# Per-tile quad loop of the graph-attention stage: how the first quad of a tile is told apart from the later ones

A Trainium2 kernel in raw Bass, reviewed for correctness before it was run.

## The reference

~~~python
import numpy as np
import jax
import jax.numpy as jnp
def _softmax(x, axis=-1):
    return jax.nn.softmax(x, axis=axis)
def _gelu(x):
    return jax.nn.gelu(x, approximate=True)
def _silu(x):
    return jax.nn.silu(x)
def _sigmoid(x):
    return jax.nn.sigmoid(x)
def _layernorm(x, axis=-1, eps=1e-05):
    m = jnp.mean(x, axis=axis, keepdims=True)
    v = jnp.var(x, axis=axis, keepdims=True)
    return (x - m) / jnp.sqrt(v + eps)
def _scatter_add(tgt, idx, src, axis=0):
    return tgt.at[idx].add(src)
def _segment_sum(src, seg, n):
    return jax.ops.segment_sum(src, seg, n)
kernel_name = 'mk_gnn_preln_d2_gnn_r16_5cc7c0'
def setup_inputs(seed: int=0):
    np.random.seed(seed)
    _w = jnp.asarray
    def _rec_inputs():
        import jax
        import jax.numpy as jnp
        _gk = jax.random.key(seed)
        x = -0.0001394 + 0.9999 * jax.random.normal(jax.random.fold_in(_gk, 1), (3125, 768), jnp.float32)
        src = jax.random.randint(jax.random.fold_in(_gk, 2), (50000,), 0, 3125, jnp.int32)
        dst = jax.random.randint(jax.random.fold_in(_gk, 3), (50000,), 0, 3125, jnp.int32)
        _o = jnp.argsort(dst, stable=True)
        src = src[_o]
        dst = dst[_o]
        return (x, src, dst)
    x, src, dst = _rec_inputs()
    def _L0_gnn_setup():
        import jax, jax.numpy as jnp
        import numpy as np
        N_NODES = 3125
        def gcn_conv(x, edge_index, W, b, n_nodes):
            src = edge_index[0]
            dst = edge_index[1]
            loop = jnp.arange(n_nodes, dtype=src.dtype)
            src = jnp.concatenate([src, loop])
            dst = jnp.concatenate([dst, loop])
            deg = jax.ops.segment_sum(jnp.ones(src.shape, x.dtype), dst, num_segments=n_nodes)
            dinv = jnp.where(deg > 0, jax.lax.rsqrt(deg), jnp.zeros_like(deg))
            norm = dinv[src] * dinv[dst]
            h = x @ W.T
            msg = h[src] * norm[:, None]
            out = jax.ops.segment_sum(msg, dst, num_segments=n_nodes)
            return out + b
        key = jax.random.key(seed)
        k1, k2, k3, k4 = jax.random.split(key, 4)
        d = 768
        n_edges = 12500
        s = 1.0 / np.sqrt(d)
        return {'x': jax.random.normal(k1, (N_NODES, d), dtype=jnp.float32), 'edge_index': jax.random.randint(k2, (2, n_edges), 0, N_NODES, dtype=jnp.int64), 'W1': jax.random.normal(k3, (d, d), dtype=jnp.float32) * s, 'b1': jnp.zeros((d,), jnp.float32), 'W2': jax.random.normal(k4, (d, d), dtype=jnp.float32) * s, 'b2': jnp.zeros((d,), jnp.float32)}
    _L0_gnn_all = _L0_gnn_setup()
    _L0_gnn_in = {k: v for k, v in _L0_gnn_all.items() if k in ('W1', 'b1', 'W2', 'b2')}
    del _L0_gnn_all
    def _L1_gnn_setup():
        import jax, jax.numpy as jnp
        import numpy as np
        N = 3125
        E = 15625
        H = 12
        D = 64
        NEG_SLOPE = 0.2
        key = jax.random.key(seed)
        k1, k2, k3, k4, k5, k6, k7 = jax.random.split(key, 7)
        h = jax.random.normal(k1, (N, H * D), dtype=jnp.float32)
        src = jnp.concatenate([jnp.arange(N, dtype=jnp.int32), jax.random.randint(k2, (E - N,), 0, N, dtype=jnp.int32)])
        dst = jnp.concatenate([jnp.arange(N, dtype=jnp.int32), jax.random.randint(k3, (E - N,), 0, N, dtype=jnp.int32)])
        xav = 1.414 / np.sqrt(D)
        W_fc = jax.random.normal(k4, (D, D), dtype=jnp.float32) * xav
        attn_l = jax.random.normal(k5, (H, D), dtype=jnp.float32) * 0.15
        attn_r = jax.random.normal(k6, (H, D), dtype=jnp.float32) * 0.15
        W_res = jax.random.normal(k7, (D, D), dtype=jnp.float32) * xav
        return {'h': h, 'W_fc': W_fc, 'attn_l': attn_l, 'attn_r': attn_r, 'W_res': W_res, 'src': src, 'dst': dst}
    _L1_gnn_all = _L1_gnn_setup()
    _L1_gnn_in = {k: v for k, v in _L1_gnn_all.items() if k in ('W_fc', 'attn_l', 'attn_r', 'W_res')}
    del _L1_gnn_all
    return {'x': x, 'src': src, 'dst': dst, 'L0_gnn_W1': _L0_gnn_in['W1'], 'L0_gnn_b1': _L0_gnn_in['b1'], 'L0_gnn_W2': _L0_gnn_in['W2'], 'L0_gnn_b2': _L0_gnn_in['b2'], 'L1_gnn_W_fc': _L1_gnn_in['W_fc'], 'L1_gnn_attn_l': _L1_gnn_in['attn_l'], 'L1_gnn_attn_r': _L1_gnn_in['attn_r'], 'L1_gnn_W_res': _L1_gnn_in['W_res']}
def reference(x, src, dst, L0_gnn_W1, L0_gnn_b1, L0_gnn_W2, L0_gnn_b2, L1_gnn_W_fc, L1_gnn_attn_l, L1_gnn_attn_r, L1_gnn_W_res):
    import jax
    import jax.numpy as jnp
    def _L0_gnn_ref(x, edge_index, W1, b1, W2, b2):
        import jax, jax.numpy as jnp
        import numpy as np
        N_NODES = 3125
        def gcn_conv(x, edge_index, W, b, n_nodes):
            src = edge_index[0]
            dst = edge_index[1]
            loop = jnp.arange(n_nodes, dtype=src.dtype)
            src = jnp.concatenate([src, loop])
            dst = jnp.concatenate([dst, loop])
            deg = jax.ops.segment_sum(jnp.ones(src.shape, x.dtype), dst, num_segments=n_nodes)
            dinv = jnp.where(deg > 0, jax.lax.rsqrt(deg), jnp.zeros_like(deg))
            norm = dinv[src] * dinv[dst]
            h = x @ W.T
            msg = h[src] * norm[:, None]
            out = jax.ops.segment_sum(msg, dst, num_segments=n_nodes)
            return out + b
        h = gcn_conv(x, edge_index, W1, b1, N_NODES)
        h = jax.nn.relu(h)
        out = gcn_conv(h, edge_index, W2, b2, N_NODES)
        return out
    def _L1_gnn_ref(h, W_fc, attn_l, attn_r, W_res, src, dst):
        import jax, jax.numpy as jnp
        import numpy as np
        N = 3125
        E = 15625
        H = 12
        D = 64
        NEG_SLOPE = 0.2
        n = h.shape[0]
        hh = h.reshape(n, H, D)
        ft = jnp.einsum('nhd,ed->nhe', hh, W_fc)
        a1 = jnp.einsum('nhd,hd->nh', ft, attn_l)
        a2 = jnp.einsum('nhd,hd->nh', ft, attn_r)
        e = jax.nn.leaky_relu(a1[src] + a2[dst], negative_slope=NEG_SLOPE)
        m = jax.ops.segment_max(e, dst, num_segments=n)
        ee = jnp.exp(e - m[dst])
        denom = jax.ops.segment_sum(ee, dst, num_segments=n)
        alpha = ee / denom[dst]
        agg = jax.ops.segment_sum(alpha[:, :, None] * ft[src], dst, num_segments=n)
        res = jnp.einsum('nhd,ed->nhe', hh, W_res)
        return jax.nn.relu((res + agg).reshape(n, H * D))
    edge_index = jnp.stack([src, dst])
    h = jnp.maximum(_layernorm(x, axis=-1), 0.0)
    x = x + _L0_gnn_ref(h, edge_index, L0_gnn_W1, L0_gnn_b1, L0_gnn_W2, L0_gnn_b2)
    h = jnp.maximum(_layernorm(x, axis=-1), 0.0)
    x = x + _L1_gnn_ref(h, L1_gnn_W_fc, L1_gnn_attn_l, L1_gnn_attn_r, L1_gnn_W_res, src, dst)
    return x
_drawn_inputs = setup_inputs
def setup_inputs(seed=0):
    import zlib
    import numpy as np
    out = dict(_drawn_inputs(seed))
    spreads = {'L0_gnn_b1': (0.0, 0.1), 'L0_gnn_b2': (0.0, 0.1)}
    factors = {}
    for name, (base, spread) in spreads.items():
        noise = np.random.default_rng([zlib.crc32(name.encode()), seed]).standard_normal(out[name].shape)
        drawn = base * np.exp(spread * noise) if base else spread * noise
        out[name] = jnp.asarray(drawn.astype(out[name].dtype))
    for name, factor in factors.items():
        out[name] = (out[name] * factor).astype(out[name].dtype)
    return out
~~~

## The kernel before

This version failed with a data race:

~~~text
RaceCondition: Single-core race (core 0)
WRITE(z) without proper synchronization with prior op READ(z) which is Activation instruction #357, but this WRITE is only synchronized with Activation instructions through #356.
Prior Instruction I-4438 : ACT Activation wait:S[s_diff]>=R[Activation_tmp_4413] out=[dt.float32@top_g_set:[[641, 48], [1, 64]]] in=[dt.float32@z_set+577:[[641, 48], [1, 64]], 0, 1, 0] func=ActivationFunctionType.Exp 
Current Instruction I-4537 : ACT Activation wait:S[s_exp]>=R[Activation_tmp_4516] out=[dt.float32@z_set+1:[[641, 48], [1, 640]]] in=[dt.float32@ps_s_set+320:[[1024, 48], [1, 640]], 0, 0.2, 0] func=ActivationFunctionType.Copy  update:S[s_low]++1
~~~

Parts that the change does not touch are left out, as marked.

~~~python
from contextlib import ExitStack
import concourse.bass as bass
from concourse import mybir
F32 = mybir.dt.float32
BF16 = mybir.dt.bfloat16
I32 = mybir.dt.int32
ALU = mybir.AluOpType
ACT = mybir.ActivationFunctionType
ds = bass.ds
P = 128
N = 3125
D = 768
E = 50000
H = 12
DH = D // H
NT = -(-N // P)
LAST = N - (NT - 1) * P
KB = D // P
HALVES = [(0, 512), (512, D - 512)]
EPS = 1e-5
SLOPE = 0.2
BIG = 3.0e38
PH = P // 2
HSTEP = 14
HCOLS = -(-(-(-E // P)) // (2 * HSTEP)) * 2 * HSTEP
HFULL = E // P
HREST = E - HFULL * P
XG = 5
PACK = 400
SHIFT = 12
UD = 32
US = P // UD
CPU = 4
UC = CPU + 1
HX = P // 2
CAP = CPU * P + HX
QC = US * CPU + US // 2
QH = QC // 2
QB = 6
QCAP = 120
KMAX = E // CAP + 2
QMAX = NT + E // CAP
UR = QB * US * UC
GB = D // US
OUT = 8192
TABLE = QC + US * UC // 2
FRONT = P
TAIL = 640
UH = US * H
WIN = CAP + HX
FH = DH + 1
FROW = H * FH + H
HG = H // US
assert N <= 1 << SHIFT and OUT > N and UR <= P and QCAP % (2 * QB) == 0 and QCAP > QMAX and QCAP * US <= 512
assert HCOLS % (2 * HSTEP) == 0 and NT % XG == 0 and E % PACK == 0 and E // PACK <= P
def gnn_kernel(nc, x, src, dst, w1t, b1, w2t, b2, wfc, wfct, attn_lt, attn_rt, wrest, out):
    ctx = ExitStack()
    def sb(stack, name, shape, dt=F32):
        return stack.enter_context(nc.sbuf_tensor(name, shape, dt))
    def pb(stack, name, cols=512, dt=F32):
        return stack.enter_context(nc.psum_tensor(name, [P, cols], dt))
    def sem(stack, name):
        return stack.enter_context(nc.semaphore(name))
# ... lines 64 to 70 left out
    with ctx:
        table1 = nc.dram_tensor("table1", (NT * P, D), F32).ap()
        table2 = nc.dram_tensor("table2", (NT * P, D), F32).ap()
        table3 = nc.dram_tensor("table3", (NT * P, FROW), F32).ap()
        res_table = nc.dram_tensor("res_table", (NT * P, D), F32).ap()
        packed = nc.dram_tensor("packed", (FRONT + E + TAIL,), F32).ap()
        same_table = nc.dram_tensor("same_table", (QCAP, US, UC * P), BF16).ap()
        unit_table = nc.dram_tensor("unit_table", (P, QCAP, TABLE), I32).ap()
# ... lines 79 to 92 left out
        with ExitStack() as st:
# ... lines 94 to 178 left out
            FILL = 4
            POOL = 6
            CONST = 13
            with nc.Block() as block:
                @block.sync
                def _(eng):
# ... lines 185 to 198 left out
                    eng.dma_start(packed[FRONT:FRONT + E].rearrange("(p c) -> p c", c=PACK), pack_f[:, :]).then_inc(u_stored, 16)
                    with eng.Fori(0, NT) as j:
                        eng.wait_ge(s_row, j + 1)
                        eng.dma_start(by_tile(table1)[:, ds(j, 1), :], nodes[:, ds(j, 1), :]).then_inc(s_st, 16)
# ... lines 203 to 208 left out
                def _(eng):
# ... lines 210 to 248 left out
                    pairs = eng.value_load(pairs_i[0:1, 0:1], min_val=1, max_val=QCAP // (2 * QB))
                    with eng.Fori(0, pairs) as i:
                        for k in range(2):
                            eng.wait_ge(u_done[k], i + 1)
# ... lines 253 to 259 left out
                def _(eng):
# ... lines 261 to 268 left out
                    eng.scalar_tensor_tensor(out=pack_f[:, :], in0=pack_d[:, :], scalar=float(1 << SHIFT), in1=pack_s[:, :], op0=ALU.mult, op1=ALU.add).then_inc(u_packed, 1)
                    with eng.Fori(0, HCOLS // HSTEP // 2) as i:
                        for par in range(2):
                            eng.wait_ge(s_hdone, i * 2 + par + 1)
# ... lines 273 to 328 left out
                    eng.sem_inc(u_dec, 1)
                    with eng.Fori(0, pairs) as i:
                        for k in range(2):
                            q0 = i * (2 * QB) + k * QB
# ... lines 333 to 361 left out
                def _(eng):
# ... lines 363 to 365 left out
                    eng.matmul(ps_h[:, 0:NT], zeros_b[:, :], zeros_b[:, 0:NT], start=True, stop=True).then_inc(s_hdone, 1)
                    with eng.Fori(0, HCOLS // HSTEP // 2) as i:
                        for par in range(2):
                            eng.wait_ge(s_lo, (i * 2 + par) * 2 + 2)
                            for k in range(HSTEP):
                                for u in range(2):
                                    last = eng.matmul(ps_h[u * PH:(u + 1) * PH, 0:NT], lo_hot[:, par, k, :], hi_hot[:, par, k, :].rearrange("p (t u) -> p t u", u=2)[:, :, u],
                                                      start=False, stop=True, skip_group_check=True)
                            last.then_inc(s_hdone, 1)
                    eng.matmul(ps_h[:, 0:NT], zeros_b[:, :], zeros_b[:, 0:NT], start=False, stop=True,
                               skip_group_check=True).then_inc(s_hdone, 1)
                    eng.wait_ge(s_counts, 1)
# ... lines 378 to 384 left out
                    eng.matmul(ps_left[:, 0:QCAP * US], ones[0:NT, :], own_rest[:, :, :].rearrange("p q s -> p (q s)"), start=True, stop=True)
                    eng.matmul(ps_c[0:UR, 128:128 + QCAP // QB], offs[:, :, :, :].rearrange("p q s c -> p (q s c)"), ones[0:NT, 0:QCAP // QB], start=True, stop=False, skip_group_check=True)
                    for b in range(QCAP // QB):
                        last = eng.matmul(ps_c[0:UR, 128 + b:129 + b], own_first[:, b * QB:(b + 1) * QB, :, :].rearrange("p q s c -> p (q s c)"),
                                          ones[0:NT, 0:1], start=False, stop=True, skip_group_check=True)
                    last.then_inc(u_pe, 1)
                    eng.wait_ge(u_step, 5)
                    pairs = eng.value_load(pairs_i[0:1, 0:1], min_val=1, max_val=QCAP // (2 * QB))
                    with eng.Fori(0, pairs) as i:
                        for k in range(2):
                            eng.wait_ge(u_rows[k], i * 16 + 16)
                            eng.transpose(ps_cols[k][:, 0:UR], rows[:, k, 1:P + 1], ident[0:UR, 0:UR]).then_inc(u_cols[k], 1)
                @block.scalar
                def _(eng):
# ... lines 399 to 404 left out
                    eng.wait_ge(s_scale, 1)
                    with eng.Fori(0, NT) as j:
                        eng.activation(nodes[:, ds(j, 1), :], nodes[:, ds(j, 1), :], ACT.Relu, bias=bi[:, ds(j, 1)],
                                       scale=sc[:, ds(j, 1)]).then_inc(s_row, 1)
        def staged(eng, lag, step):
            assert (NT - lag) % 2 == 0
            for j in range(lag):
                step(j, j % 2)
            with eng.Fori(0, (NT - lag) // 2) as i:
                for b in range(2):
                    step(i * 2 + lag + b, (lag + b) % 2)
            for j in range(NT, NT + lag):
                step(j, j % 2)
        def has(j, back):
            return not isinstance(j, int) or 0 <= j - back < NT
        def quads_of(eng, j, body):
            first = eng.value_load(qptr[0:1, ds(j, 1)], min_val=0, max_val=QMAX - 1)
            end = eng.value_load(qptr[0:1, ds(j + 1, 1)], min_val=1, max_val=QMAX)
            with eng.Fori(first, end) as q:
                body(q)
            return end
        def convolution(tag, table, wt, bias, first):
            with ExitStack() as st:
                ring = sb(st, f"ring{tag}", [P, QC, D])
                hot = [sb(st, f"hot{t}{tag}", [P, 2 * UC, UD]) for t in range(2)]
# ... lines 430 to 455 left out
                def block_of(par, s, g):
                    c0 = (s // 2) * 512 + (s % 2) * GB
                    return ps_sum[par][g * UD:(g + 1) * UD, c0:c0 + GB]
                with nc.Block() as block:
                    @block.gpsimd
                    def _(eng):
                        total = eng.value_load(qptr[0:1, NT:NT + 1], min_val=1, max_val=QMAX)
                        for t in range(2):
                            eng.wait_ge(cleared[t], 1)
                        with eng.Fori(0, total) as q:
                            for t in range(2):
                                eng.wait_ge(slot_ready[t], q + 1)
                                for u in range(2):
                                    eng.wait_ge(unit_done[t * 2 + u], q + 1)
                                    eng.sem_inc(asked, 1)
                                    for c in range(CPU):
                                        k = t * QH + u * CPU + c
                                        eng.indirect_dma_start(out=ring[:, k, :], out_offset=None, in_=table,
                                                               in_offset=bass.IndirectOffsetOnAxis(ap=slot[t][:, u * CPU + c:u * CPU + c + 1], axis=0),
                                                               bounds_check=NT * P - 1, oob_is_err=False).then_inc(rows_in[t * 2 + u], 16)
                                eng.wait_ge(half_done[t], q + 1)
                                eng.sem_inc(asked, 1)
                                eng.indirect_dma_start(out=ring[:, t * QH + QH - 1, :], out_offset=None, in_=table,
                                                       in_offset=bass.IndirectOffsetOnAxis(ap=slot[t][:, QH - 1:QH], axis=0),
                                                       bounds_check=NT * P - 1, oob_is_err=False).then_inc(extra_in[t], 16)
                    @block.sync
                    def _(eng):
# ... lines 483 to 486 left out
                    def _(eng):
                        def next_slot(t, q):
                            eng.activation(slot[t][:, :], units[:, ds(q, 1), t * QH:(t + 1) * QH].rearrange("p a c -> p (a c)"), ACT.Copy).then_inc(slot_ready[t], 1)
                        def copy_own(j):
                            eng.activation(own[:, :], node(j), ACT.Copy).then_inc(s_own, 1)
                            if not first:
                                if not isinstance(j, int) or j >= 1:
                                    eng.wait_ge(s_xl, j * 16)
# ... lines 495 to 500 left out
                        def step(j):
                            if has(j, 0):
# ... lines 503 to 509 left out
                                if not isinstance(j, int) or j + 1 < NT:
                                    eng.wait_ge(s_used, j + 1)
                                    copy_own(j + 1)
                            if first and has(j, 2):
                                jj = j - 2
                                eng.wait_ge(s_b, jj + 2)
# ... lines 516 to 521 left out
                        for j in range(2):
                            step(j)
                        with eng.Fori(2, NT - 2) as j:
                            step(j)
                        for j in range(NT - 2, NT + 2):
                            step(j)
                        if first:
                            eng.wait_ge(s_st, NT * 16)
                    @block.tensor
                    def _(eng):
# ... lines 532 to 535 left out
                        eng.wait_ge(s_w, 80)
                        def add(par, s, hots, rows, start=False):
                            for g in range(US):
                                last = eng.matmul(block_of(par, s, g), hots, rows[:, g * GB:(g + 1) * GB], start=start, stop=True, skip_group_check=True)
# ... lines 540 to 572 left out
                    def _(eng):
# ... lines 574 to 581 left out
                        def step(j, par):
# ... lines 583 to 594 left out
                            if has(j, 1):
                                jj = j - 1
                                eng.wait_ge(s_y, jj + 1)
                                if first:
                                    eng.scalar_tensor_tensor(out=node(jj), in0=ps_y[:, 0:D], scalar=dinv[:, ds(jj, 1)], in1=bias_b[:, :], op0=ALU.mult, op1=ALU.add).then_inc(s_b, 1)
                                else:
# ... lines 601 to 611 left out
        convolution("a", table1, w1t, b1, True)
        convolution("b", table2, w2t, b2, False)
        by_unit.close()
        with ExitStack() as st:
# ... lines 616 to 643 left out
            HK = KB // 2
            def heads_of(par):
                return ft[:, par, 0:H * FH].rearrange("p (h c) -> p h c", c=FH)
            def products_of(half):
                return ps_f[half][:, :].rearrange("p (k c) -> p k c", c=512)
            with nc.Block() as block:
                @block.sync
                def _(eng):
# ... lines 652 to 659 left out
                    def store(j, par):
                        eng.wait_ge(s_r, j * 2 + 4)
                        eng.dma_start(by_tile(res_table)[:, ds(j, 1), :], res[:, par:par + 1, :, :].rearrange("p a k c -> p a (k c)")).then_inc(s_rst[par], 16)
                        eng.dma_start(by_tile(table3)[:, ds(j, 1), :], ft[:, par:par + 1, :]).then_inc(s_rst[par], 16)
                    with eng.Fori(0, NT // 2) as i:
                        for par in range(2):
                            store(i * 2 + par, par)
# ... lines 667 to 670 left out
                def _(eng):
# ... lines 672 to 714 left out
                    step(1, 1, None)
                    with eng.Fori(1, NT // 2) as i:
                        for par in range(2):
                            step(i * 2 + par, par, i * 32)
                    step(NT - 1, 0, 32 * (NT // 2), False)
                @block.scalar
                def _(eng):
                    eng.wait_ge(s_var, 1)
                    eng.activation(std[:, :], std[:, :], ACT.Sqrt).then_inc(s_sqrt, 1)
                    eng.wait_ge(s_ready, 1)
                    def norm(j, par):
                        eng.activation(h2[:, par, :], nodes[:, ds(j, 1), :].rearrange("p a d -> p (a d)"), ACT.Relu, bias=bi[:, ds(j, 1)], scale=std[:, ds(j, 1)]).then_inc(s_h2, 1)
                    def features(j, par, stored):
                        for half in range(2):
                            eng.wait_ge(s_f, j * 2 + half + 1)
                            if stored is not None and half == 0:
                                eng.wait_ge(s_rst[par], stored)
                            eng.activation(heads_of(par)[:, half * 2 * HK:(half + 1) * 2 * HK, 0:DH].rearrange("p (k t) c -> p k t c", t=2),
                                           products_of(half)[:, :, 0:P].rearrange("p k (t c) -> p k t c", t=2), ACT.Copy).then_inc(s_fc, 1)
                    def step(j, par, stored, more=True):
                        if more:
                            eng.wait_ge(s_t, j + 1)
                            norm(j + 2, par)
                        features(j, par, stored)
                    norm(0, 0)
                    norm(1, 1)
                    step(0, 0, None)
                    step(1, 1, None)
                    with eng.Fori(1, NT // 2 - 1) as i:
                        for par in range(2):
                            step(i * 2 + par, par, i * 32)
                    for j in range(NT - 3, NT):
                        step(j, j % 2, 32 * (j // 2), j + 2 < NT)
                @block.tensor
                def _(eng):
                    eng.wait_ge(s_w, 64)
                    eng.matmul(ps_f[0][:, 0:2 * H], wfc2[:, :, :].rearrange("p a d -> p (a d)"), attn_t[:, :], start=True, stop=True).then_inc(s_fold, 1)
                    eng.wait_ge(s_ready, 1)
                    def transposes(j, par):
                        eng.wait_ge(s_h2, j + 1)
                        for k in range(KB):
                            last = eng.transpose(ps_t[:, k * P:(k + 1) * P], h2[:, par, k * P:(k + 1) * P], ident[:, :])
                        last.then_inc(s_t, 1)
                    def products(j, par, half):
                        eng.wait_ge(s_r, j * 2 + half + 1)
                        for k in range(HK):
                            kk = half * HK + k
                            last = eng.matmul(ps_f[half][:, k * 512:k * 512 + 2 * P + 4], h2_t[:, par, kk * P:(kk + 1) * P], maps[:, kk, :], start=True, stop=True)
                        last.then_inc(s_f, 1)
                    def step(j, par, more=True):
                        eng.wait_ge(s_tc, j + 1)
                        products(j, par, 0)
                        if more:
                            transposes(j + 1, 1 - par)
                        products(j, par, 1)
                    transposes(0, 0)
                    with eng.Fori(0, NT // 2) as i:
                        for par in range(2):
                            step(i * 2 + par, par)
                    step(NT - 1, 0, False)
        before_gat.close()
        with ExitStack() as st:
            HWC = H * UD
            NC_ = US * UC
            USED = 2 * NC_
            ring = [sb(st, f"ring{b}", [P, QC, FROW]) for b in range(2)]
            slot = [sb(st, f"slot{b}", [P, TABLE], I32) for b in range(2)]
            hot = sb(st, "hot", [P, UC, P], BF16)
            hot_t = sb(st, "hot_t", [P, UC, P])
            hot_w = sb(st, "hot_w", [P, 2, HWC])
            a1_c = sb(st, "a1_c", [P, UC, UH])
            a2_blk = sb(st, "a2_blk", [P, UH])
            z = sb(st, "z", [UH, 1 + WIN])
            top = sb(st, "top_g", [UH, 1 + WIN])
            same = sb(st, "same_g", [UH, 1 + WIN], BF16)
            run = sb(st, "run", [UH, 2])
            odd = sb(st, "odd", [UH, 1])
            even = sb(st, "even", [UH, 1])
            row_no = sb(st, "row_no", [UH, 4])
            ex = sb(st, "ex", [UH, 4])
            lift = sb(st, "lift", [UH, UD])
            lifts = sb(st, "lifts", [P, US * HG])
            first_of = sb(st, "first_of", [P, US, UH], BF16)
            head_of = sb(st, "head_of", [UH, US, US, HG])
            ident_b = sb(st, "ident_b", [P, P], BF16)
            rden = sb(st, "rden", [P, 2, US * HG // 2])
            res = sb(st, "res_g", [P, D])
            ps_acc = pb(st, "ps_acc", 1024)
            ps_s = pb(st, "ps_s", 1024)
            ps_ht = pb(st, "ps_ht", 1024, BF16)
            ps_w = pb(st, "ps_w", 512)
            ps_n = pb(st, "ps_n", 1024)
            landed = [[sem(st, f"landed{b}{t}") for t in range(2)] for b in range(2)]
            slot_in = [sem(st, f"slot_in{b}") for b in range(2)]
            cleared = [sem(st, f"cleared{b}") for b in range(2)]
            same_in = sem(st, "same_in")
            res_in = sem(st, "res_in")
            out_st = sem(st, "out_st")
            asked = sem(st, "asked_g")
            pe_next = sem(st, "pe_next")
            sp_next = sem(st, "sp_next")
            g_const = sem(st, "g_const")
            g_mask = sem(st, "g_mask")
            hot_made = sem(st, "hot_made")
            hot_tr = sem(st, "hot_tr")
            hot_tc = sem(st, "hot_tc")
            a1_in = sem(st, "a1_in")
            a2_made = sem(st, "a2_made")
            s_sum = sem(st, "s_sum")
            s_low = sem(st, "s_low")
            s_diff = sem(st, "s_diff")
            s_exp = sem(st, "s_exp")
            s_w = sem(st, "s_w_g")
            hw_made = sem(st, "hw_made")
            hw_used = sem(st, "hw_used")
            s_chain = sem(st, "s_chain")
            o_den = sem(st, "o_den")
            o_made = sem(st, "o_made")
            o_nat = sem(st, "o_nat")
            o_sum = sem(st, "o_sum")
            o_fin = sem(st, "o_fin")
            r_chain = sem(st, "r_chain")
            r_diff = sem(st, "r_diff")
            r_exp = sem(st, "r_exp")
            r_hot = sem(st, "r_hot")
            r_lift = sem(st, "r_lift")
            r_all = sem(st, "r_all")
            r_done = sem(st, "r_done")
            W0 = 320
            def window(c0, n):
                return ps_s[0:UH, W0 + c0:W0 + c0 + n]
            def acc_of(s, g, k):
                c0 = (s // 2) * 512 + (s % 2) * HG * FH + k * FH
                return ps_acc[g * UD:(g + 1) * UD, c0:c0 + FH]
            def acc_bank(b):
                return ps_acc[:, b * 512:b * 512 + 2 * HG * FH].rearrange("p (k c) -> p k c", c=FH)
            def acc_all():
                return ps_acc[:, :].rearrange("p (b x) -> p b x", b=2)[:, :, 0:2 * HG * FH].rearrange("p b (k c) -> p b k c", c=FH)
            def chunk_at(s, c):
                t, u = s // 2, s % 2
                return t * QH + QH - 1 if c == 0 else t * QH + u * CPU + c - 1
            ORDER = [(s, c) for s in range(US) for c in (1, 2, 3, 4, 0)]
            def node(j):
                return nodes[:, ds(j, 1), :].rearrange("p a d -> p (a d)")
            def by_parity(eng, q, body):
                which = eng.snap(q % 2)
                with eng.If(which < 1):
                    body(0)
                with eng.Else():
                    body(1)
            def tile_quads(eng, j, body):
                first = eng.value_load(qptr[0:1, ds(j, 1)], min_val=0, max_val=QMAX - 1)
                end = eng.value_load(qptr[0:1, ds(j + 1, 1)], min_val=1, max_val=QMAX)
                by_parity(eng, first, lambda b: body(first, b, True))
                with eng.Fori(first + 1, end) as q:
                    by_parity(eng, q, lambda b: body(q, b, False))
                return end
            def tiles(eng, step):
                step(0)
                with eng.Fori(1, NT) as j:
                    step(j)
            def has_before(j):
                return not isinstance(j, int) or j > 0
            with nc.Block() as block:
                @block.gpsimd
                def _(eng):
                    eng.memset(head_of[:, :, :, :], 0.0).then_inc(g_mask, 1)
                    eng.iota(row_no[:, 0:1], pattern=[[0, 1]], base=0, channel_multiplier=1, allow_small_or_imprecise_dtypes=True).then_inc(g_mask, 1)
                    eng.wait_ge(g_mask, 2)
                    eng.affine_select(out=head_of[:, :, :, :], in_=head_of[:, :, :, :], compare_op=ALU.not_equal, fill=1.0, base=0,
                                      pattern=[[-HG, US], [-H, US], [-1, HG]], channel_multiplier=1).then_inc(g_const, 1)
                    total = eng.value_load(qptr[0:1, NT:NT + 1], min_val=1, max_val=QMAX)
                    for b in range(2):
                        eng.wait_ge(cleared[b], 1)
                    with eng.Fori(0, total) as q:
                        def gather(b):
                            eng.wait_ge(slot_in[b], q * 8 + 16 - 8 * b)
                            for t in range(2):
                                eng.wait_ge(hw_used, q * NC_ + t * (NC_ // 2) + USED - 2 * NC_ + NC_ // 2)
                                eng.sem_inc(asked, 1)
                                for c in range(QH):
                                    eng.indirect_dma_start(out=ring[b][:, t * QH + c, :], out_offset=None, in_=table3,
                                                           in_offset=bass.IndirectOffsetOnAxis(ap=slot[b][:, t * QH + c:t * QH + c + 1], axis=0),
                                                           bounds_check=NT * P - 1, oob_is_err=False).then_inc(landed[b][t], 16)
                        by_parity(eng, q, gather)
                @block.sync
                def _(eng):
                    def load_slot(b, q):
                        eng.dma_start(slot[b][:, :], unit_table[:, ds(q, 1), :].rearrange("p a c -> p (a c)")).then_inc(slot_in[b], 16)
                    def load_same(q):
                        for s in range(US):
                            row = same_table[ds(q, 1), s, :]
                            rows_ = same[s * H:(s + 1) * H, :]
                            if s % 2:
                                eng.dma_start(rows_[:, 1:1 + CAP], row[:, HX:HX + CAP].to_broadcast([H, CAP])).then_inc(same_in, 16)
                            else:
                                eng.dma_start(rows_[:, 1 + HX:1 + CAP], row[:, P:UC * P].to_broadcast([H, CPU * P])).then_inc(same_in, 16)
                                eng.dma_start(rows_[:, 1 + CAP:1 + WIN], row[:, 0:HX].to_broadcast([H, HX])).then_inc(same_in, 16)
                    def store(jj):
                        eng.wait_ge(o_fin, jj + 2)
                        eng.sem_inc(sp_next, 1)
                        if isinstance(jj, int) and jj == NT - 1:
                            eng.dma_start(out[jj * P:N, :], nodes[0:LAST, jj, :]).then_inc(out_st, 16)
                        else:
                            whole = out[0:(NT - 1) * P, :].rearrange("(t p) d -> p t d", p=P)
                            eng.dma_start(whole[:, ds(jj, 1), :], nodes[:, ds(jj, 1), :]).then_inc(out_st, 16)
                    def load_res(j):
                        eng.dma_start(res[:, :], by_tile(res_table)[:, ds(j, 1), :].rearrange("p a d -> p (a d)")).then_inc(res_in, 16)
                    for b in range(2):
                        load_slot(b, b)
                    eng.wait_ge(g_const, 2)
                    load_same(0)
                    load_res(0)
                    def step(j):
                        def follow(q, b, k0):
                            for t in range(2):
                                eng.wait_ge(landed[b][t], q * (8 * QH) + 16 * QH - 8 * QH * b)
                                eng.sem_inc(sp_next, 1)
                            eng.wait_ge(hot_made, q + 1)
                            eng.sem_inc(sp_next, 1)
                            load_slot(b, q + 2)
                            eng.wait_ge(s_diff, q + 1)
                            eng.sem_inc(sp_next, 1)
                            load_same(q + 1)
                        tile_quads(eng, j, follow)
                        if has_before(j):
                            store(j - 1)
                            load_res(j)
                    tiles(eng, step)
                    store(NT - 1)
                    eng.wait_ge(out_st, NT * 16)
                @block.scalar
                def _(eng):
                    eng.sem_inc(hot_tc, 1)
                    eng.sem_inc(s_exp, 1)
                    eng.wait_ge(g_const, 2)
                    def a2_of(j):
                        for s in range(US):
                            r = slice(s * UD, (s + 1) * UD)
                            last = eng.activation(a2_blk[r, s * H:(s + 1) * H], a2[r, ds(j, 1), :].rearrange("p a h -> p (a h)"), ACT.Copy)
                        last.then_inc(a2_made, 1)
                    def step(j):
                        def follow(q, b, k0):
                            eng.wait_ge(hot_tr, q + 1)
                            eng.activation(hot_t[:, :, :].rearrange("p c e -> p (c e)"), ps_ht[:, 0:UC * P], ACT.Copy).then_inc(hot_tc, 1)
                            for t in range(2):
                                eng.wait_ge(landed[b][t], q * (8 * QH) + 16 * QH - 8 * QH * b)
                            eng.wait_ge(s_sum, q + 1)
                            by_unit_ = a1_c[:, :, :].rearrange("p c (s h) -> p s c h", h=H)
                            for s in range(US):
                                k = chunk_at(s, 1)
                                eng.activation(by_unit_[:, s, 1:UC, :], ring[b][:, k:k + CPU, H * FH:FROW], ACT.Copy)
                            for t in range(2):
                                last = eng.activation(by_unit_[:, 2 * t:2 * t + 2, 0, :], ring[b][:, t * QH + QH - 1, H * FH:FROW].unsqueeze(1).to_broadcast([P, 2, H]), ACT.Copy)
                            last.then_inc(a1_in, 1)
                            eng.wait_ge(s_sum, q + 2)
                            eng.wait_ge(s_exp, q + 1)
                            eng.activation(z[:, 1:1 + WIN], window(0, WIN), ACT.Copy, scale=SLOPE).then_inc(s_low, 1)
                            if k0:
                                eng.sem_inc(r_exp, 1)
                            else:
                                eng.wait_ge(r_diff, q + 1)
                                eng.activation(ex[:, 1:2], ex[:, 0:1], ACT.Exp).then_inc(r_exp, 1)
                            eng.wait_ge(s_diff, q + 1)
                            eng.activation(top[:, 0:HX], z[:, 1 + CAP:1 + WIN], ACT.Exp)
                            eng.activation(top[:, HX:P], z[:, 1:1 + HX], ACT.Exp)
                            eng.activation(top[:, P:P + CPU * P], z[:, 1 + HX:1 + CAP], ACT.Exp).then_inc(s_exp, 1)
                        end = tile_quads(eng, j, follow)
                        if not isinstance(j, int) or j + 1 < NT:
                            eng.wait_ge(s_sum, end + 1)
                            a2_of(j + 1)
                    a2_of(0)
                    step(0)
                    with eng.Fori(1, NT - 1) as j:
                        step(j)
                    step(NT - 1)
                @block.tensor
                def _(eng):
                    eng.sem_inc(s_sum, 1)
                    eng.sem_inc(s_w, 1)
                    eng.sem_inc(hw_used, USED)
                    eng.wait_ge(g_const, 2)
                    def natural(j):
                        eng.wait_ge(o_made, j + 1)
                        eng.wait_ge(o_fin, j + 1)
                        o = hot_w[:, :, :].rearrange("p b c -> p (b c)")
                        for g in range(US):
                            for s in range(US):
                                c0 = (g // 2) * 512 + (g % 2) * GB
                                last = eng.matmul(ps_n[s * UD:(s + 1) * UD, c0:c0 + GB], ident[:, g * UD:(g + 1) * UD], o[:, s * GB:(s + 1) * GB],
                                                  start=g % 2 == 0, stop=True, skip_group_check=True)
                        last.then_inc(o_nat, 1)
                    def rescale(q, j):
                        eng.wait_ge(o_fin, j + 1)
                        eng.wait_ge(r_done, q + 1)
                        for s in range(US):
                            last = eng.matmul(ps_n[0:UH, 0:UD], first_of[:, s, :], hot[:, 1 - s % 2, s * UD:(s + 1) * UD], start=s == 0, stop=s == US - 1)
                        last.then_inc(r_hot, 1)
                        eng.wait_ge(r_lift, q + 1)
                        eng.sem_inc(pe_next, 1)
                        for g in range(US):
                            last = eng.matmul(ps_n[g * UD:(g + 1) * UD, 64:64 + US * HG], lift[:, :], head_of[:, g, :, :].rearrange("p s k -> p (s k)"), start=True, stop=True)
                        last.then_inc(r_all, 1)
                    def step(j):
                        def visit(q, b, k0):
                            eng.wait_ge(hot_made, q + 1)
# ... lines 1021 to 1026 left out
                            ht = hot_t[:, :, :].rearrange("p c e -> p (c e)")
                            eng.matmul(window(0, HX), a2_blk[:, :], ht[:, HX:P], start=True, stop=False, skip_group_check=True)
                            eng.matmul(window(HX, P), a2_blk[:, :], ht[:, P:2 * P], start=False, stop=False, skip_group_check=True)
                            eng.matmul(window(HX + P, 3 * P), a2_blk[:, :], ht[:, 2 * P:5 * P], start=True, stop=False, skip_group_check=True)
                            eng.matmul(window(CAP, HX), a2_blk[:, :], ht[:, 0:HX], start=False, stop=False, skip_group_check=True)
                            eng.wait_ge(a1_in, q + 1)
                            eng.matmul(window(0, HX), a1_c[:, 0, :], ident[:, HX:P], start=False, stop=True, skip_group_check=True)
                            for c in range(CPU):
                                eng.matmul(window(HX + c * P, P), a1_c[:, 1 + c, :], ident[:, :], start=False, stop=True, skip_group_check=True)
                            eng.matmul(window(CAP, HX), a1_c[:, 0, :], ident[:, 0:HX], start=False, stop=True, skip_group_check=True).then_inc(s_sum, 1)
                            if k0:
                                eng.sem_inc(r_hot, 1)
# ... lines 1039 to 1182 left out
def kernel(**inputs):
    import numpy as np
    import concourse.bacc as bacc
    from concourse.bass_utils import run_bass_kernel_spmd
    nc = bacc.Bacc("TRN2", target_bir_lowering=False, num_devices=1)
    given = {k: np.asarray(v) for k, v in inputs.items()}
    laid = {
# ... lines 1190 to 1197 left out
    for name, a in laid.items():
        a = np.ascontiguousarray(a)
        arrays[f"in_{name}"] = a
        args.append(nc.dram_tensor(f"in_{name}", a.shape, mybir.dt.from_np(a.dtype), kind="ExternalInput").ap())
    args.append(nc.dram_tensor("out_x", (N, D), F32, kind="ExternalOutput").ap())
# ... lines 1203 to 1206 left out
~~~

## The change

Each node tile owns a run of quads `[first, end)`. The first quad of a tile takes a shorter path (`k0=True`) that skips the online-softmax rescale. The change runs every quad, the first included, from a single `Fori(first, end)` and picks the body at run time from `nth = q - first` and the parity of `q`. SP, ACT, PE and DVE share `tile_quads`, so they keep visiting the same quads in the same order.

~~~diff
--- before.py
+++ after.py
@@ -864,11 +864,14 @@
                     body(1)
             def tile_quads(eng, j, body):
                 first = eng.value_load(qptr[0:1, ds(j, 1)], min_val=0, max_val=QMAX - 1)
                 end = eng.value_load(qptr[0:1, ds(j + 1, 1)], min_val=1, max_val=QMAX)
-                by_parity(eng, first, lambda b: body(first, b, True))
-                with eng.Fori(first + 1, end) as q:
-                    by_parity(eng, q, lambda b: body(q, b, False))
+                with eng.Fori(first, end) as q:
+                    nth = eng.snap(q - first)
+                    with eng.If(nth < 1):
+                        by_parity(eng, q, lambda b: body(q, b, True))
+                    with eng.Else():
+                        by_parity(eng, q, lambda b: body(q, b, False))
                 return end
             def tiles(eng, step):
                 step(0)
                 with eng.Fori(1, NT) as j:
~~~

## The check

The check is the build for the chip, then a run in the instruction-level simulator with its race detector on. The run must end, and the outputs must be finite and agree with the reference within bounds. The ways it can end:

A. it passes
B. a data race: two accesses to the same memory (SBUF, PSUM or DRAM) that nothing orders, a PSUM bank conflict among them
C. a semaphore race: a wait that different increments can meet, or an increment or clear that is not ordered with a wait and can change what the wait sees
D. deadlock or hang: instructions wait on each other for ever, whether the build finds the cycle, the simulator stops, or the run times out
E. NaN or inf turns up in an output or on the way
F. wrong values: finite, but they differ from the reference by more than the check allows
G. a read of memory that was never written or still holds another tile's data, or an access out of bounds
H. the build refuses the kernel: no space, an operand or instruction that the hardware rules do not allow, or a check of the builder such as low-precision accumulation
I. the chip stops the program with an error

## The review, before the run

**What the old report says.** The flagged read is the first `top` Exp, which waits on `Activation_tmp_4413` and is I-4438, 25 ids later. The flagged write is the `z` Copy, 21 ids after `Activation_tmp_4516`. If `q + 1` is computed once per body, at the `hot_tr` wait, the Copy comes about 21 ids later. A `k0=False` body then adds the `r_diff` wait, the `ex` Exp, the `s_diff` wait and the `top` Exp, which makes 25. A `k0=True` body adds three. So the reader was most likely in the old `Fori(first + 1, end)` loop.

**Why that loop matters.** A 32-node unit has about 512 edges against `CAP` = 576, so most tiles hold one quad and the old loop had zero trips. If an empty `Fori` still runs its body once, tile j also visits quad `end`, and tile j+1 visits it again. The second visit waits for `s_exp >= q + 1`, which an older quad already met. `s_diff` then orders ACT only up to the `ex` Exp, which is "through #356". The report fits this reading closely.

**The new loop.** `Fori(first, end)` has at least one trip as long as each tile owns a quad, as `quads_of` in the convolutions already assumes. Each quad is visited once per engine.

**Counts, with one visit per quad.**
- `s_exp`: 1 at the start, +1 per quad. Before quad q it reaches q+1 only after the last Exp of q-1. That closes the reported race on `z`.
- `s_sum`: 1 at the start. `a1_c` is rewritten at `q + 1`, after the PE reads of q-1. The window is read at `q + 2`. `a2_of(j + 1)` waits for `end + 1`, so all of tile j's window matmuls are done.
- `landed[b][t]`: 9 gathers of 16 per visit of b. The wait `q*72 + 144 - 72*b` gives 144, 144, 288, 288. Safe.
- `slot_in[b]`: 16, 16, 32, 32, matching `load_slot(b, q + 2)`.
- `hw_used`: starts at 40. Quad 2, t=0 needs 50, half of quad 0's 20 uses. Ring reuse is ordered.
- `load_slot(q + 2)` stays inside `QCAP` = 120, since `QMAX` = 111.
- `r_exp`, `r_hot`: a `k0` quad increments by `sem_inc`, a later quad from the instruction, so both stay at one per quad. For ACT, the `s_exp` wait orders an earlier `ex` Exp before the next `sem_inc`.

**Registers and branches.** `nth` and `which` pass through `snap`, so neither goes stale when the loop register moves. `q % 2` is traced in both arms of the outer `If`, so a value cached across arms would be wrong. The old tmp ids point to `q + 1` being recomputed per body. `first` now lives through the loop, which costs little. `q - first` is never negative at run time, though its static range may be.

**Deadlock.** SP follows tile j, then runs `store(j - 1)`, which waits for `o_fin >= j + 1`; `load_res(j)` comes after. Nothing in `follow` for tile j needs `res` of tile j. No cycle shows in the visible code.

**PSUM.** The window groups share banks. `window(0, 64)` and `window(HX + P, ...)` carry `start=True` as the first writes in their banks; the others use `start=False`. The Trainium skill's page "PSUM — Partial Sum Buffer" says a starting matmul clears the accumulate bits of its whole bank on the quadrants written. One start per bank is therefore right: columns 320 to 511 are bank 0, and from 512 on bank 1.

**Numerics.** The mean degree is 16, so a node without edges is very unlikely.

**Least trust.** The tile-end path deserves the least trust: `natural`, `hot_w` reused as `o`, `ps_n` shared with `rescale`, and the start of `ps_acc` on a `k0` quad. The old run stopped near the first tile boundary, so it gave little evidence about this path, and most of its vector side is not shown. A further race is the likeliest remaining failure, then wrong values.

Chances: A 0.60, B 0.14, C 0.04, D 0.06, E 0.03, F 0.07, G 0.02, H 0.03, I 0.01.

Forecast: A

## The result

The version failed with a semaphore race.

~~~text
SemaphoreRace: The program ends on core 0 but no engine of the core is ordered after these semaphore increments. Wait for each on core 0 before the program ends (a plain Pool drain also waits for Pool's own DMAs):
  semaphore $215 same_in: SP (I-4079) (incremented it to 2416), SP (I-4082) (incremented it to 2432), SP (I-4087) (incremented it to 2448), 2 more, and last SP (I-4102) (incremented it to 2496)
~~~

## The repair

A later version passed the same check. Against the failing version:

~~~diff
--- before.py
+++ after.py
@@ -939,18 +939,27 @@
                             eng.wait_ge(s_diff, q + 1)
                             eng.sem_inc(sp_next, 1)
                             load_same(q + 1)
                         tile_quads(eng, j, follow)
                         if has_before(j):
                             store(j - 1)
                             load_res(j)
                     tiles(eng, step)
                     store(NT - 1)
+                    total = eng.value_load(qptr[0:1, NT:NT + 1], min_val=1, max_val=QMAX)
+                    eng.wait_ge(same_in, total * (24 * US) + 24 * US)
+                    eng.sem_inc(sp_next, 1)
+                    def last_slots(b):
+                        eng.wait_ge(slot_in[b], total * 8 + 16 - 8 * b)
+                        eng.sem_inc(sp_next, 1)
+                        eng.wait_ge(slot_in[1 - b], total * 8 + 16 + 8 * b)
+                        eng.sem_inc(sp_next, 1)
+                    by_parity(eng, total, last_slots)
                     eng.wait_ge(out_st, NT * 16)
                 @block.scalar
                 def _(eng):
                     eng.sem_inc(hot_tc, 1)
                     eng.sem_inc(s_exp, 1)
                     eng.wait_ge(g_const, 2)
                     def a2_of(j):
                         for s in range(US):
                             r = slice(s * UD, (s + 1) * UD)
~~~

## Why

**The fault.** SP prefetches one quad ahead. Before the tiles it issues `load_same(0)`, and the body of every quad ends with `load_same(q + 1)`. Nothing suppresses this on the last quad, so it loads masks for quad `total`. No engine visits that quad: the `tile_quads` loops stop at `end`, and the gather loop runs `eng.Fori(0, total)`. SP then finishes with a single wait on a DMA semaphore, `eng.wait_ge(out_st, NT * 16)`. No printed line waits for the last group of `same_in`.

**The arithmetic.** `US` is 4. In one `load_same`, an odd `s` issues one DMA and an even `s` issues two, which makes six DMAs and 96 counts. The last increment is 2496 = 26 × 96, so there were 26 calls: `load_same(0)` and one for each of 25 quads. The first 25 calls reach 2400.

The message names 2416, 2432, 2448, two more, and 2496. These are exactly the six DMAs of the 26th call, `load_same(25)`, issued with `q` = 24. The first 25 groups were ordered and the surplus one was not.

**Why it appears now.** The change does not touch these lines. The earlier version had the same prefetch and the same ending, but stopped at a data race before its end. With the single `Fori(first, end)` loop the run reached the end, where the tool asks whether increments are still unordered. The change therefore uncovered this fault and did not create it.

**The repair.** The line that answers the message is `eng.wait_ge(same_in, total * (24 * US) + 24 * US)`. With `total` = 25 it waits for 2400 + 96 = 2496. It uses the run-time `total`, because the number of quads depends on the data. This is a real ordering: SP cannot end before the last mask load has landed. The useless load itself remains.

**The rest of the repair.** `last_slots` treats the same pattern in `load_slot(b, q + 2)`, which runs two quads ahead.
- For `slot_in[0]` there are 14 loads, or 224 counts. The last printed gather, at `q` = 24, waits for 208.
- For `slot_in[1]` there are 13 loads, or 208 counts. The last gather, at `q` = 23, waits for 192.
- `by_parity(eng, total, last_slots)` at `total` = 25 takes `b` = 1 and waits for 208 and 224, which is every load.

By the printed counts both semaphores lacked a final wait, yet the message names only `same_in`. Whether the tool lists one semaphore at a time, a left-out line waits on `slot_in`, or something else explains it is not settled. No run with the `same_in` wait alone is shown.

The `eng.sem_inc(sp_next, 1)` lines repeat a pattern that the file has after many of its waits, and they increment another semaphore. Whether they are needed is not shown.

Skipping `load_same(q + 1)` on the last quad would be another cure for `same_in` (not run).

The repaired version passes with additions only at SP's end. No other fault that this check catches was left in the changed loop.

## On a chip

Damage to this kernel's output is unlikely: nothing visits quad `total`, and the output stores are awaited through `out_st`. Still, the Trainium skill's page "DMA: Bandwidth & Descriptors" says that completion is not FIFO per issuing engine and that a DMA semaphore must be 0 at first use, so a wait on another DMA's semaphore does not in general prove that a load has landed. No chip run is shown.

## The review in hindsight

The review missed it. It saw a prefetch past the end and closed it as a bounds question: "`load_slot(q + 2)` stays inside `QCAP` = 120". That assumed a load nobody uses needs only a legal address. For `slot_in` it checked "16, 16, 32, 32", the first trips, and never compared the final total with the final wait. `same_in` does not appear in its list of counts at all.

Printed lines were enough for suspicion: `load_same(q + 1)` runs on the last quad, every printed loop over this stage's quads stops at `end` or `total`, and the only DMA semaphore SP waits on at its end is `out_st`. For `slot_in` an excess of one load per buffer over the waits of the printed gather could be counted. For `same_in` the consumer's waits are left out, so certainty was not available.

Its claim that the changed loop removes the reported race was sound as far as the runs show. The count of 25 quads over `NT` = 25 tiles also fits its view that the old second loop usually had no trips. The place it trusted least, the tile-end path, was not where the run failed.

## What to carry to other kernels

For every DMA semaphore, compare the total incremented over the whole program with the largest value any engine waits for. A loop that prefetches one or two trips ahead without a guard can leave the loads of up to that many trips with no consumer, and an in-range address does not settle them: guard the last prefetches that no engine waits for, or wait for them before the end. When a change removes a failure that stopped the run early, examine the ending of every engine afresh, since the earlier run never tested it.
